# A change to a kernel

A Trainium2 kernel in Tile. Each change is traced through the code before it is run; then its result is given, and at the end why.

## The inputs

From the reference program:

~~~python
kernel_name = 'mk_cond_resid_d2_seqx_r8_66e575'
~~~

The reference program's inputs, by name, type and shape:

~~~text
x: float32 [8, 128, 512]
itok_B_0_15: int32 [8]
itok_Bx16_0_63: int32 [8, 16]
itok_B_207_1644: int32 [8]
L0_cond_weight: float32 [16, 512, 512]
L1_cond_Wq: float32 [4096, 512]
L1_cond_Wk: float32 [1024, 512]
L1_cond_Wv: float32 [1024, 512]
L1_cond_Wo: float32 [512, 4096]
L1_cond_q_norm_w: float32 [128]
L1_cond_k_norm_w: float32 [128]
L1_cond_k_cache: float32 [64, 32, 8, 128]
L1_cond_v_cache: float32 [64, 32, 8, 128]
~~~

## The kernel

This version passes the check below.

~~~python
import math
from contextlib import ExitStack
import numpy as np
import concourse.bass as bass
import concourse.tile as tile
from concourse import mybir
from concourse.masks import make_identity
from concourse._compat import with_exitstack
FP = mybir.dt.float32
FR = mybir.dt.float32r
BF = mybir.dt.bfloat16
I32 = mybir.dt.int32
AF = mybir.ActivationFunctionType
ALU = mybir.AluOpType
AX = mybir.AxisListType
PSUM = bass.MemoryType.PSUM
DRAM = bass.MemoryType.DRAM
P = 128
B = 8
S = 128
HID = 512
KC = HID // P
D = 128
H2 = D // 2
HQ, HK = 32, 8
REP = HQ // HK
PAGES, PSIZE, NPP = 64, 32, 16
L = NPP * PSIZE
LC = L // P
LA = L + S
NC = LA // P
NADAPT = 16
G = HK
WIN = (REP + 2) * D
THETA = 10000.0
EPS = 1e-6
SCALE = 1.0 / float(np.sqrt(D))
NEG = -1e30
TWO_PI_1 = 6.28125
TWO_PI_2 = math.floor((2 * math.pi - TWO_PI_1) * 2**20) / 2**20
TWO_PI_3 = 2 * math.pi - TWO_PI_1 - TWO_PI_2
ROUND = 1.5 * 2**23
PI_BELOW = 3.1415925
@with_exitstack
def lora_then_paged_attention(
    ctx: ExitStack,
    tc: tile.TileContext,
    x: bass.AP,
    x_t: bass.AP,
    adapter_ids: bass.AP,
    block_table: bass.AP,
    seqlens: bass.AP,
    lora_w: bass.AP,
    w_in: bass.AP,
    w_out: bass.AP,
    q_norm_w: bass.AP,
    k_norm_w: bass.AP,
    kv_cache: bass.AP,
    inv_freq: bass.AP,
    out: bass.AP,
):
    nc = tc.nc
    const = ctx.enter_context(tc.tile_pool(name="const", bufs=1))
    wts = ctx.enter_context(tc.tile_pool(name="wts", bufs=1))
    stage = ctx.enter_context(tc.tile_pool(name="stage", bufs=1))
    cache = ctx.enter_context(tc.tile_pool(name="cache", bufs=2))
    dram = ctx.enter_context(tc.tile_pool(name="dram", bufs=1, space=DRAM))
    ps_sc = ctx.enter_context(tc.tile_pool(name="ps_sc", bufs=2, space=PSUM))
    ps_tr = ctx.enter_context(tc.tile_pool(name="ps_tr", bufs=2, space=PSUM))
    ps_o = ctx.enter_context(tc.tile_pool(name="ps_o", bufs=1, space=PSUM))
    ps_mm = ctx.enter_context(tc.tile_pool(name="ps_mm", bufs=1, space=PSUM))
    ids_i = const.tile([1, B], I32, name="ids_i")
    nc.scalar.dma_start(out=ids_i, in_=adapter_ids.unsqueeze(0))
    bt_s = const.tile([1, B * NPP], I32, name="bt_s")
    nc.sync.dma_start(out=bt_s, in_=block_table.rearrange("b n -> (b n)").unsqueeze(0))
    acc = const.tile([P, B, HID], FP, name="acc")
    def split(hi, lo, src, hi_eng=None, lo_eng=None):
        (hi_eng or nc.scalar.copy)(hi, src)
        (lo_eng or nc.vector.tensor_tensor)(lo, src, hi.bitcast(FP), ALU.subtract)
    def products(psum, pairs):
        last = len(pairs) - 1
        for n, ((ah, al), (bh, bl)) in enumerate(pairs):
            nc.tensor.matmul(psum, lhsT=al, rhs=bh, start=(n == 0), stop=False)
            nc.tensor.matmul(psum, lhsT=ah, rhs=bl, start=False, stop=False)
            nc.tensor.matmul(psum, lhsT=ah, rhs=bh, start=False, stop=(n == last))
    kvs = [dram.tile([HK, NPP, 2, PSIZE * D], FP, name=f"kvs_{b}") for b in range(B)]
    def copy_page(b, j, eng):
        at = b * NPP + j
        page = eng.value_load(bt_s[0:1, at : at + 1], min_val=0, max_val=PAGES - 1)
        eng.dma_start(
            out=kvs[b][:, j],
            in_=kv_cache[bass.ds(page, 1)].rearrange("n h t f -> (n h) t f"),
        )
    raws = {}
    W = {}
    def load_in(g):
        raws["in", g] = stage.tile([P, KC, WIN], FP, tag="rin", name=f"rin_{g}")
        nc.sync.dma_start(out=raws["in", g], in_=w_in[g])
    def load_out(g):
        raws["out", g] = stage.tile([P, REP, HID], FP, tag="ro", name=f"ro_{g}")
        nc.sync.dma_start(out=raws["out", g], in_=w_out[g])
    def split_w(which, g, n):
        raw = raws[which, g][:, n, :]
        width = WIN if which == "in" else HID
        hi = wts.tile([P, width], FR, tag=f"{which}h{n}", name=f"{which}h_{g}_{n}")
        lo = wts.tile([P, width], FR, tag=f"{which}l{n}", name=f"{which}l_{g}_{n}")
        split(hi, lo, raw, lo_eng=(nc.gpsimd if n % 2 else nc.vector).tensor_tensor)
        W[which, n] = (hi, lo)
    x1s = [dram.tile([P, 2, KC, S], FP, name=f"x1s_{b}") for b in range(B)]
    first = {}
    def load_lora(b):
        wr = stage.tile([P, KC, HID], FP, tag="ro", name=f"lw_{b}")
        xt = stage.tile([P, KC, S], FP, tag="xt", name=f"xt_{b}")
        xn = stage.tile([P, HID], FP, tag="xn", name=f"xn_{b}")
        m = nc.scalar.value_load(ids_i[0:1, b : b + 1], min_val=0, max_val=NADAPT - 1)
        nc.scalar.dma_start(
            out=wr, in_=lora_w[bass.ds(m, 1)].rearrange("m p c o -> (m p) c o")
        )
        nc.scalar.dma_start(out=xt, in_=x_t[b])
        nc.scalar.dma_start(out=xn, in_=x[b])
        first[b] = (wr, xt, xn)
    def lora(b):
        wr, xt, xn = first.pop(b)
        xh = stage.tile([P, KC, S], FR, tag="xh", name=f"xh_{b}")
        xl = stage.tile([P, KC, S], FR, tag="xl", name=f"xl_{b}")
        split(xh, xl, xt)
        y = ps_mm.tile([P, HID], FP, tag="mm", name=f"y_{b}")
        for c in range(KC):
            wh = stage.tile([P, HID], FR, tag="lwh", bufs=2, name=f"lwh_{b}_{c}")
            wl = stage.tile([P, HID], FR, tag="lwl", bufs=2, name=f"lwl_{b}_{c}")
            split(wh, wl, wr[:, c], lo_eng=(nc.gpsimd if c % 2 else nc.vector).tensor_tensor)
            nc.tensor.matmul(y, lhsT=xl[:, c], rhs=wh, start=(c == 0), stop=False)
            nc.tensor.matmul(y, lhsT=xh[:, c], rhs=wl, start=False, stop=False)
            nc.tensor.matmul(y, lhsT=xh[:, c], rhs=wh, start=False, stop=(c == KC - 1))
            if c == 1:
                yield
        nc.vector.tensor_tensor(acc[:, b, :], y, xn, ALU.add)
        t = ps_tr.tile([P, 4, P], FP, tag="tr", name=f"x1t_{b}")
        for c in range(KC):
            nc.tensor.transpose(t[:, c, :], acc[:, b, c * P : (c + 1) * P], ident)
        x1 = cache.tile([P, 2, KC, S], FR, tag="x1", name=f"x1_{b}")
        split(x1[:, 0], x1[:, 1], t)
        nc.sync.dma_start(out=x1s[b], in_=x1.bitcast(FP))
        st[b].x1 = x1
        yield
    class Step:
        pass
    steps = [(g, b) for g in range(G) for b in range(B)]
    st = [Step() for _ in steps]
    load_lora(0)
    for j in range(NPP):
        copy_page(0, j, nc.sync)
    len_i = const.tile([P, B], I32, name="len_i")
    nc.scalar.dma_start(out=len_i, in_=seqlens.partition_broadcast(P))
    wn = const.tile([P, 2, D], FP, name="wn")
    nc.scalar.dma_start(out=wn[:, 0, :], in_=q_norm_w.partition_broadcast(P))
    nc.scalar.dma_start(out=wn[:, 1, :], in_=k_norm_w.partition_broadcast(P))
    ident = const.tile([P, P], FP, name="ident")
    make_identity(nc, ident)
    par = const.tile([P, 1], I32, name="par")
    nc.gpsimd.iota(par, pattern=[[0, 1]], base=0, channel_multiplier=1)
    CW = const.tile([P, 2, B, D], FP, name="CW")
    SW = const.tile([P, 2, B, D], FP, name="SW")
    mask = const.tile([P, B, LA], BF, name="mask")
    len_f = const.tile([P, B], FP, name="len_f")
    nc.vector.tensor_copy(len_f, len_i)
    with tc.tile_pool(name="rope", bufs=1) as rp:
        key_no = rp.tile([P, L], FP, name="key_no")
        nc.gpsimd.iota(
            key_no,
            pattern=[[1, L]],
            base=0,
            channel_multiplier=0,
            allow_small_or_imprecise_dtypes=True,
        )
        nc.gpsimd.memset(mask[:, :, L:LA], 0.0)
        for b in range(B):
            nc.vector.tensor_scalar(
                mask[:, b, 0:L], key_no, len_f[:, b : b + 1], NEG, ALU.is_ge, ALU.mult
            )
        ivf = rp.tile([P, H2], FP, name="ivf")
        nc.scalar.dma_start(out=ivf, in_=inv_freq.partition_broadcast(P))
        par_f = rp.tile([P, 1], FP, name="par_f")
        nc.vector.tensor_copy(par_f, par)
        pos = rp.tile([P, B], FP, name="pos")
        nc.vector.tensor_scalar(pos, len_f, par_f, None, ALU.add)
        ang = rp.tile([P, B, H2], FP, name="ang")
        nc.vector.tensor_tensor(
            ang,
            pos.unsqueeze(2).to_broadcast([P, B, H2]),
            ivf.unsqueeze(1).to_broadcast([P, B, H2]),
            ALU.mult,
        )
        turns = rp.tile([P, B, H2], FP, name="turns")
        nc.vector.tensor_scalar(turns, ang, 1.0 / (2 * math.pi), ROUND, ALU.mult, ALU.add)
        nc.vector.tensor_scalar(turns, turns, ROUND, None, ALU.subtract)
        for part in (TWO_PI_1, TWO_PI_2, TWO_PI_3):
            nc.vector.scalar_tensor_tensor(
                out=ang, in0=turns, scalar=-part, in1=ang, op0=ALU.mult, op1=ALU.add
            )
        nc.vector.tensor_scalar(ang, ang, PI_BELOW, -PI_BELOW, ALU.min, ALU.max)
        sin = rp.tile([P, B, H2], FP, name="sin")
        nc.scalar.activation(sin, ang, AF.Sin)
        cos = rp.tile([P, B, H2], FP, name="cos")
        nc.scalar.activation(cos, ang, AF.Abs)
        nc.vector.tensor_scalar(cos, cos, -1.0, math.pi / 2, ALU.mult, ALU.add)
        nc.scalar.activation(cos, cos, AF.Sin)
        for n in range(2):
            w1 = wn[:, n, 0:H2].unsqueeze(1).to_broadcast([P, B, H2])
            w2 = wn[:, n, H2:D].unsqueeze(1).to_broadcast([P, B, H2])
            nc.vector.tensor_tensor(CW[:, n, :, 0:H2], cos, w1, ALU.mult)
            nc.vector.tensor_tensor(CW[:, n, :, H2:D], cos, w2, ALU.mult)
            nc.vector.tensor_tensor(SW[:, n, :, H2:D], sin, w1, ALU.mult)
            nc.vector.tensor_tensor(SW[:, n, :, 0:H2], sin, w2, ALU.mult)
            nc.vector.tensor_scalar(SW[:, n, :, 0:H2], SW[:, n, :, 0:H2], -1.0, None, ALU.mult)
    mhalf = const.tile([P, REP + 1], FP, name="mhalf")
    nc.vector.memset(mhalf, -0.5)
    work = ctx.enter_context(tc.tile_pool(name="work", bufs=2))
    probs = ctx.enter_context(tc.tile_pool(name="probs", bufs=2 * REP))
    pts = ctx.enter_context(tc.tile_pool(name="pts", bufs=2))
    small = ctx.enter_context(tc.tile_pool(name="small", bufs=4))
    def load_cache(i):
        g, b = steps[i]
        s = st[i]
        s.kc = cache.tile([P, NPP, PSIZE], FP, tag="kc", name=f"kc_{i}")
        nc.sync.dma_start(
            out=s.kc, in_=kvs[b][g, :, 0].rearrange("n (d s) -> d n s", s=PSIZE)
        )
        s.vc = cache.tile([P, LC, D], FP, tag="vc", name=f"vc_{i}")
        v = kvs[b][g, :, 1].rearrange("(c q) (s d) -> q s c d", c=LC, s=PSIZE)
        for q in range(4):
            nc.sync.dma_start(out=s.vc[q * PSIZE : (q + 1) * PSIZE], in_=v[q])
    def rope(i, t, heads, table, dst, ss):
        g, b = steps[i]
        n = heads
        sq = work.tile([P, REP, D], FP, tag="sq", bufs=1, name=f"sq_{i}_{table}")
        nc.scalar.activation(sq[:, 0:n, :], t, AF.Square)
        nc.vector.tensor_tensor(
            dst, t, CW[:, table, b, :].unsqueeze(1).to_broadcast([P, n, D]), ALU.mult
        )
        sw = work.tile([P, REP, D], FP, tag="sw", bufs=1, name=f"sw_{i}_{table}")
        for lo, hi in ((0, H2), (H2, 0)):
            nc.vector.tensor_tensor(
                sw[:, 0:n, lo : lo + H2],
                t[:, :, hi : hi + H2],
                SW[:, table, b, lo : lo + H2].unsqueeze(1).to_broadcast([P, n, H2]),
                ALU.mult,
            )
        nc.gpsimd.tensor_tensor(dst, dst, sw[:, 0:n, :], ALU.add)
        nc.vector.tensor_reduce(ss, sq[:, 0:n, :], AX.X, ALU.add)
    def load_x1(i):
        if i < B:
            return
        s = st[i]
        s.x1 = cache.tile([P, 2, KC, S], FR, tag="x1", name=f"x1_{i}")
        nc.sync.dma_start(out=s.x1.bitcast(FP), in_=x1s[steps[i][1]])
    def x1_chunks(i, w):
        x1 = st[i].x1
        return [
            ((x1[:, 0, c, :], x1[:, 1, c, :]), tuple(t[:, w] for t in W["in", c]))
            for c in range(KC)
        ]
    def project_kv(i):
        g, b = steps[i]
        s = st[i]
        s.q = work.tile([P, REP + 1, D], FP, tag="q", bufs=1, name=f"q_{i}")
        s.ss = small.tile([P, REP + 1], FP, tag="ss", name=f"ss_{i}")
        s.kh = work.tile([P, LA], FR, tag="kh", name=f"kh_{i}")
        s.kl = work.tile([P, LA], FR, tag="kl", name=f"kl_{i}")
        s.nh = work.tile([P, D], FR, tag="nh", bufs=3, name=f"nh_{i}")
        s.nl = work.tile([P, D], FR, tag="nl", bufs=3, name=f"nl_{i}")
        y = ps_mm.tile([P, HID], FP, tag="mm", name=f"kv_{i}")
        products(y[:, 0 : 2 * D], x1_chunks(i, slice(REP * D, WIN)))
        t = y[:, 0:D].rearrange("p (h d) -> p h d", d=D)
        rope(i, t, 1, 1, s.q[:, REP : REP + 1, :], s.ss[:, REP : REP + 1])
        split(s.nh, s.nl, y[:, D : 2 * D])
    def project_q(i):
        g, b = steps[i]
        s = st[i]
        y = ps_mm.tile([P, HID], FP, tag="mm", name=f"pq_{i}")
        ch = x1_chunks(i, slice(0, REP * D))
        for n, c in enumerate(ch):
            (ah, al), (bh, bl) = c
            nc.tensor.matmul(y, lhsT=al, rhs=bh, start=(n == 0), stop=False)
            nc.tensor.matmul(y, lhsT=ah, rhs=bl, start=False, stop=False)
            nc.tensor.matmul(y, lhsT=ah, rhs=bh, start=False, stop=(n == KC - 1))
            if n == 1:
                yield
        t = y.rearrange("p (h d) -> p h d", d=D)
        rope(i, t, REP, 0, s.q[:, 0:REP, :], s.ss[:, 0:REP])
        s.rs = small.tile([P, REP + 1], FP, tag="rs", name=f"rs_{i}")
        nc.vector.tensor_scalar(s.ss, s.ss, 1.0 / D, EPS, ALU.mult, ALU.add)
        nc.gpsimd.tensor_tensor(s.rs, s.ss, mhalf, ALU.pow)
        s.qs = small.tile([P, REP], FP, tag="qs", name=f"qs_{i}")
        s.nqs = small.tile([P, REP], FP, tag="nqs", name=f"nqs_{i}")
        nc.vector.tensor_scalar(s.qs, s.rs[:, 0:REP], SCALE, None, ALU.mult)
        nc.vector.tensor_scalar(s.nqs, s.rs[:, 0:REP], -SCALE, None, ALU.mult)
        nc.gpsimd.tensor_scalar(
            s.q[:, REP, :], s.q[:, REP, :], s.rs[:, REP : REP + 1], 1.0, ALU.mult, ALU.mult
        )
        yield
    def split_values(i):
        s = st[i]
        s.vh = work.tile([P, LC, D], FR, tag="vh", name=f"vh_{i}")
        s.vl = work.tile([P, LC, D], FR, tag="vl", name=f"vl_{i}")
        split(s.vh, s.vl, s.vc, lo_eng=nc.gpsimd.tensor_tensor)
    def split_keys(i):
        s = st[i]
        split(
            s.kh[:, 0:L],
            s.kl[:, 0:L],
            s.kc.rearrange("p n s -> p (n s)"),
            lo_eng=nc.gpsimd.tensor_tensor,
        )
    def turn_qk(i):
        s = st[i]
        s.qh = work.tile([P, REP, S], FR, tag="qh", name=f"qh_{i}")
        s.ql = work.tile([P, REP, S], FR, tag="ql", name=f"ql_{i}")
        t = ps_tr.tile([P, 4, P], FP, tag="tr", name=f"qt_{i}")
        for h in range(REP):
            nc.tensor.transpose(t[:, h, :], s.q[:, h, :], ident)
        split(s.qh, s.ql, t)
        t = ps_tr.tile([P, 4, P], FP, tag="tr", name=f"kt_{i}")
        nc.tensor.transpose(t[:, 0, :], s.q[:, REP, :], ident)
        split(s.kh[:, L:LA], s.kl[:, L:LA], t[:, 0, :])
    HA = LA // 2
    def scores(i, r):
        g, b = steps[i]
        s = st[i]
        if r == 0:
            s.mx = small.tile([P, REP], FP, tag="mx", name=f"mx_{i}")
            s.nb = small.tile([P, REP], FP, tag="nb", name=f"nb_{i}")
            s.sm = small.tile([P, REP], FP, tag="sm", name=f"sm_{i}")
            s.rc = small.tile([P, REP], FP, tag="rc", name=f"rc_{i}")
            s.pr = []
        one = slice(r, r + 1)
        sc = ps_sc.tile([P, 2, 512], FP, tag="sc", name=f"sc_{i}_{r}")
        for n in range(2):
            keys = slice(n * HA, (n + 1) * HA)
            products(
                sc[:, n, 0:HA],
                [((s.qh[:, r, :], s.ql[:, r, :]), (s.kh[:, keys], s.kl[:, keys]))],
            )
        p = probs.tile([P, LA], FP, tag="p", name=f"p_{i}_{r}")
        nc.vector.tensor_tensor_reduce(
            out=p.rearrange("p (n k) -> p n k", n=2),
            in0=sc[:, :, 0:HA],
            in1=mask[:, b, :].rearrange("p (n k) -> p n k", n=2),
            scale=1.0,
            scalar=-3.0e38,
            op0=ALU.add,
            op1=ALU.max,
            accum_out=s.mx[:, one],
        )
        nc.vector.tensor_tensor(s.nb[:, one], s.mx[:, one], s.nqs[:, one], ALU.mult)
        nc.scalar.activation(
            p, p, AF.Exp, bias=s.nb[:, one], scale=s.qs[:, one], accum_out=s.sm[:, one]
        )
        nc.vector.reciprocal(s.rc[:, one], s.sm[:, one])
        nc.gpsimd.tensor_scalar(p, p, s.rc[:, one], 1.0, ALU.mult, ALU.mult)
        s.pr.append(p)
    def turn_p(i, c):
        s = st[i]
        if c == 0:
            s.pT = {}
            s.o = ps_o.tile([P, HID], FP, tag="mm", name=f"o_{i}")
        t = ps_tr.tile([P, 4, P], FP, tag="tr", name=f"pt_{i}_{c}")
        for r in range(REP):
            nc.tensor.transpose(t[:, r, :], s.pr[r][:, c * P : (c + 1) * P], ident)
        t = t.rearrange("p r q -> p (r q)")
        hi = pts.tile([P, REP * S], FR, tag="pth", name=f"pth_{i}_{c}")
        lo = pts.tile([P, REP * S], FR, tag="ptl", name=f"ptl_{i}_{c}")
        split(hi, lo, t)
        s.pT[c] = (hi, lo)
    def values(i, c):
        s = st[i]
        bh, bl = s.pT.pop(c)
        ah, al = (s.vh[:, c, :], s.vl[:, c, :]) if c < LC else (s.nh, s.nl)
        nc.tensor.matmul(s.o, lhsT=al, rhs=bh, start=(c == 0), stop=False)
        nc.tensor.matmul(s.o, lhsT=ah, rhs=bh, start=False, stop=False)
        nc.tensor.matmul(s.o, lhsT=ah, rhs=bl, start=False, stop=(c == NC - 1))
        if c == NC - 1:
            s.oh = work.tile([P, REP, S], FR, tag="oh", bufs=1, name=f"oh_{i}")
            s.ol = work.tile([P, REP, S], FR, tag="ol", bufs=1, name=f"ol_{i}")
            split(
                s.oh.rearrange("p r q -> p (r q)"), s.ol.rearrange("p r q -> p (r q)"), s.o
            )
    def output(i):
        g, b = steps[i]
        s = st[i]
        y = ps_mm.tile([P, HID], FP, tag="mm", name=f"out_{i}")
        for h in range(REP):
            ah, al = s.oh[:, h, :], s.ol[:, h, :]
            bh, bl = W["out", h]
            nc.tensor.matmul(y, lhsT=al, rhs=bh, start=(h == 0), stop=False)
            nc.tensor.matmul(y, lhsT=ah, rhs=bl, start=False, stop=False)
            nc.tensor.matmul(y, lhsT=ah, rhs=bh, start=False, stop=(h == REP - 1))
            if h == 1:
                yield
        if g < G - 1:
            nc.vector.tensor_tensor(acc[:, b, :], y, acc[:, b, :], ALU.add)
        else:
            r = work.tile([P, HID], FP, tag="r", bufs=1, name=f"r_{b}")
            nc.vector.tensor_tensor(r, y, acc[:, b, :], ALU.add)
            nc.sync.dma_start(out=out[b], in_=r)
        st[i] = None
        yield
    N = len(steps)
    def run(gen):
        for _ in gen:
            pass
    run(lora(0))
    load_in(0)
    load_lora(1)
    for c in range(KC):
        split_w("in", 0, c)
    for j in range(NPP):
        copy_page(1, j, nc.sync)
    load_cache(0)
    project_kv(0)
    run(project_q(0))
    run(lora(1))
    load_lora(2)
    for j in range(NPP):
        copy_page(2, j, nc.sync)
    load_cache(1)
    split_keys(0)
    turn_qk(0)
    project_kv(1)
    run(project_q(1))
    split_keys(1)
    turn_qk(1)
    run(lora(2))
    load_out(0)
    split_values(0)
    for h in range(REP):
        split_w("out", 0, h)
    for r in range(REP):
        scores(0, r)
    load_lora(3)
    for i, (g, b) in enumerate(steps):
        nxt, nn = i + 1 < N, i + 2 < N
        if b == 3 and g + 1 < G:
            load_in(g + 1)
        if b == 6 and g + 1 < G:
            load_out(g + 1)
        if i + 3 < B:
            for j in range(NPP):
                copy_page(i + 3, j, nc.sync)
        if nn:
            load_cache(i + 2)
        if i + 3 < N:
            load_x1(i + 3)
        first_layer = lora(i + 3) if i + 3 < B else iter(())
        proj = project_q(i + 2) if nn else iter(())
        outp = output(i - 1) if i else iter(())
        turn_p(i, 0)
        if nxt:
            split_values(i + 1)
        if nn:
            project_kv(i + 2)
        for c in range(NC):
            if c < 4 and nxt:
                scores(i + 1, c)
            if c + 1 < NC:
                turn_p(i, c + 1)
            values(i, c)
            if c in (0, 1):
                next(proj, None)
            if c in (2, 3):
                next(outp, None)
            if c in (3, 4):
                next(first_layer, None)
        if i + 4 < B:
            load_lora(i + 4)
        if b == B - 3 and g + 1 < G:
            for c in range(KC):
                split_w("in", g + 1, c)
        if b == 0 and g:
            for h in range(REP):
                split_w("out", g, h)
        if nn:
            split_keys(i + 2)
            turn_qk(i + 2)
    run(output(N - 1))
_OUT = ((B, S, HID), "float32")
def _inv_freq():
    e = np.arange(0, D, 2, dtype=np.float32) / np.float32(D)
    power = np.power(THETA, e.astype(np.float64)).astype(np.float32)
    return np.float32(1.0) / power
def _laid_out(inputs):
    a = {name: np.asarray(v) for name, v in inputs.items()}
    x = a["x"]
    lora = a["L0_cond_weight"].reshape(NADAPT, HID, KC, P)
    wq = a["L1_cond_Wq"].reshape(G, REP * D, KC, P)
    wk = a["L1_cond_Wk"].reshape(G, D, KC, P)
    wv = a["L1_cond_Wv"].reshape(G, D, KC, P)
    kv = np.stack(
        [
            a["L1_cond_k_cache"].transpose(0, 2, 3, 1).reshape(PAGES, HK, D * PSIZE),
            a["L1_cond_v_cache"].transpose(0, 2, 1, 3).reshape(PAGES, HK, PSIZE * D),
        ],
        axis=2,
    )
    laid = {
        "x": x,
        "x_t": x.reshape(B, S, KC, P).transpose(0, 3, 2, 1),
        "adapter_ids": a["itok_B_0_15"],
        "block_table": a["itok_Bx16_0_63"],
        "seqlens": a["itok_B_207_1644"],
        "lora_w": lora.transpose(0, 3, 2, 1),
        "w_in": np.concatenate([wq, wk, wv], axis=1).transpose(0, 3, 2, 1),
        "w_out": a["L1_cond_Wo"].reshape(HID, G, REP, D).transpose(1, 3, 2, 0),
        "q_norm_w": a["L1_cond_q_norm_w"],
        "k_norm_w": a["L1_cond_k_norm_w"],
        "kv_cache": kv,
        "inv_freq": _inv_freq(),
    }
    return {f"in_{name}_dram": np.ascontiguousarray(v) for name, v in laid.items()}
def kernel(**inputs):
    import concourse.bacc as bacc
    from concourse.bass_utils import run_bass_kernel_spmd
    nc = bacc.Bacc("TRN2", target_bir_lowering=False, num_devices=1)
    arrays = _laid_out(inputs)
    args = [
        nc.dram_tensor(name, a.shape, mybir.dt.from_np(a.dtype), kind="ExternalInput").ap()
        for name, a in arrays.items()
    ]
    shape, dtype = _OUT
    args.append(
        nc.dram_tensor("out_0_dram", shape, mybir.dt.from_np(np.dtype(dtype)), kind="ExternalOutput").ap()
    )
    with tile.TileContext(nc, schedule_with_timeline_sim=True) as tc:
        lora_then_paged_attention(tc, *args)
    r = run_bass_kernel_spmd(nc, [arrays], core_ids=[0])
    return r.results[0]["out_0_dram"]
~~~

## The check

Each version is built for the chip and then run in the instruction-level simulator with its race detector on. The run must end, and the outputs must be finite and agree with the reference within bounds. A version can fail by a data race, a semaphore race, a deadlock, NaN or inf, wrong values, a read of memory that it has not written, or a refusal by the build. The simulator fills memory that was never written with NaN and refuses most reads of bytes that still belong to an earlier tile. Tile gives a tile its slot at its first write; tiles of one tag take their slots in the order in which the code first writes them, while other ready work may be reordered; a deadlock over slots is found when the kernel is built. The race detector takes semaphore waits and drains, with what follows from them, as order. Queue order serves between TensorE's matmuls and transposes, except in the row-tile case below; on another engine it does not order a compute instruction's write after an earlier compute instruction's read, whatever the distance. It also counts as data races, when nothing orders them, two engines on one PSUM bank and 32-partition quadrant, reads included; two matmuls from different row tiles of one tiling mode into one bank and quadrant; and two Pool instructions in which different Q7 cores both read or both write the same 16 partitions, the cores being counted from each operand's start partition. A wait on an engine's compute instruction covers its earlier compute instructions. Most reads of SBUF or PSUM bytes last written under another tensor's name are refused, padding included.

## Change 1, to the kernel above

~~~diff
--- before.py
+++ after.py
@@ -31,7 +31,11 @@
 NC = LA // P
 NADAPT = 16
 G = HK
-WIN = (REP + 2) * D
+WQK = (REP + 1) * D
+WIN = WQK + D
+Q, R = 4, 32
+X = LA // Q
+ND = 2
 THETA = 10000.0
 EPS = 1e-6
 SCALE = 1.0 / float(np.sqrt(D))
@@ -106,7 +110,14 @@
         lo = wts.tile([P, width], FR, tag=f"{which}l{n}", name=f"{which}l_{g}_{n}")
         split(hi, lo, raw, lo_eng=(nc.gpsimd if n % 2 else nc.vector).tensor_tensor)
         W[which, n] = (hi, lo)
-    x1s = [dram.tile([P, 2, KC, S], FP, name=f"x1s_{b}") for b in range(B)]
+    CX = 2 * KC * S
+    cs = [dram.tile([P, CX + 4 * D], FP, name=f"cs_{b}") for b in range(B)]
+    def constants(i):
+        s = st[i]
+        t = cache.tile([P, CX + 4 * D], FR, tag="cs", name=f"cs_{i}")
+        s.x1 = t[:, 0:CX].rearrange("p (h c s) -> p h c s", h=2, c=KC)
+        s.tab = t[:, CX:].bitcast(FP).rearrange("p (t n d) -> p t n d", t=2, n=2)
+        return t
     first = {}
     def load_lora(b):
         wr = stage.tile([P, KC, HID], FP, tag="ro", name=f"lw_{b}")
@@ -121,13 +132,12 @@
         first[b] = (wr, xt, xn)
     def lora(b):
         wr, xt, xn = first.pop(b)
-        xh = stage.tile([P, KC, S], FR, tag="xh", name=f"xh_{b}")
-        xl = stage.tile([P, KC, S], FR, tag="xl", name=f"xl_{b}")
+        parts = stage.tile([P, 6, HID], FP, tag="rin", name=f"lp_{b}").bitcast(FR)
+        xh, xl = (parts[:, n].rearrange("p (c s) -> p c s", c=KC) for n in (4, 5))
         split(xh, xl, xt)
         y = ps_mm.tile([P, HID], FP, tag="mm", name=f"y_{b}")
         for c in range(KC):
-            wh = stage.tile([P, HID], FR, tag="lwh", bufs=2, name=f"lwh_{b}_{c}")
-            wl = stage.tile([P, HID], FR, tag="lwl", bufs=2, name=f"lwl_{b}_{c}")
+            wh, wl = parts[:, c % 2], parts[:, 2 + c % 2]
             split(wh, wl, wr[:, c], lo_eng=(nc.gpsimd if c % 2 else nc.vector).tensor_tensor)
             nc.tensor.matmul(y, lhsT=xl[:, c], rhs=wh, start=(c == 0), stop=False)
             nc.tensor.matmul(y, lhsT=xh[:, c], rhs=wl, start=False, stop=False)
@@ -138,10 +148,10 @@
         t = ps_tr.tile([P, 4, P], FP, tag="tr", name=f"x1t_{b}")
         for c in range(KC):
             nc.tensor.transpose(t[:, c, :], acc[:, b, c * P : (c + 1) * P], ident)
-        x1 = cache.tile([P, 2, KC, S], FR, tag="x1", name=f"x1_{b}")
-        split(x1[:, 0], x1[:, 1], t)
-        nc.sync.dma_start(out=x1s[b], in_=x1.bitcast(FP))
-        st[b].x1 = x1
+        at = constants(b)
+        split(st[b].x1[:, 0], st[b].x1[:, 1], t)
+        nc.sync.dma_start(out=cs[b][:, 0:CX], in_=at[:, 0:CX].bitcast(FP))
+        nc.sync.dma_start(out=at[:, CX:].bitcast(FP), in_=cs[b][:, CX:])
         yield
     class Step:
         pass
@@ -159,12 +169,11 @@
     make_identity(nc, ident)
     par = const.tile([P, 1], I32, name="par")
     nc.gpsimd.iota(par, pattern=[[0, 1]], base=0, channel_multiplier=1)
-    CW = const.tile([P, 2, B, D], FP, name="CW")
-    SW = const.tile([P, 2, B, D], FP, name="SW")
     mask = const.tile([P, B, LA], BF, name="mask")
     len_f = const.tile([P, B], FP, name="len_f")
     nc.vector.tensor_copy(len_f, len_i)
     with tc.tile_pool(name="rope", bufs=1) as rp:
+        tab = rp.tile([P, B, 2, 2, D], FP, name="tab")
         key_no = rp.tile([P, L], FP, name="key_no")
         nc.gpsimd.iota(
             key_no,
@@ -173,10 +182,16 @@
             channel_multiplier=0,
             allow_small_or_imprecise_dtypes=True,
         )
-        nc.gpsimd.memset(mask[:, :, L:LA], 0.0)
+        quads = mask.rearrange("p b (a x) -> p b a x", x=X)
+        nc.gpsimd.memset(quads[:, :, :, P:X], 0.0)
         for b in range(B):
             nc.vector.tensor_scalar(
-                mask[:, b, 0:L], key_no, len_f[:, b : b + 1], NEG, ALU.is_ge, ALU.mult
+                quads[:, b, :, 0:P],
+                key_no.rearrange("p (a x) -> p a x", x=P),
+                len_f[:, b : b + 1],
+                NEG,
+                ALU.is_ge,
+                ALU.mult,
             )
         ivf = rp.tile([P, H2], FP, name="ivf")
         nc.scalar.dma_start(out=ivf, in_=inv_freq.partition_broadcast(P))
@@ -208,17 +223,24 @@
         for n in range(2):
             w1 = wn[:, n, 0:H2].unsqueeze(1).to_broadcast([P, B, H2])
             w2 = wn[:, n, H2:D].unsqueeze(1).to_broadcast([P, B, H2])
-            nc.vector.tensor_tensor(CW[:, n, :, 0:H2], cos, w1, ALU.mult)
-            nc.vector.tensor_tensor(CW[:, n, :, H2:D], cos, w2, ALU.mult)
-            nc.vector.tensor_tensor(SW[:, n, :, H2:D], sin, w1, ALU.mult)
-            nc.vector.tensor_tensor(SW[:, n, :, 0:H2], sin, w2, ALU.mult)
-            nc.vector.tensor_scalar(SW[:, n, :, 0:H2], SW[:, n, :, 0:H2], -1.0, None, ALU.mult)
+            nc.vector.tensor_tensor(tab[:, :, 0, n, 0:H2], cos, w1, ALU.mult)
+            nc.vector.tensor_tensor(tab[:, :, 0, n, H2:D], cos, w2, ALU.mult)
+            nc.vector.tensor_tensor(tab[:, :, 1, n, H2:D], sin, w1, ALU.mult)
+            nc.vector.tensor_tensor(tab[:, :, 1, n, 0:H2], sin, w2, ALU.mult)
+        nc.vector.tensor_scalar(
+            tab[:, :, 1, :, 0:H2], tab[:, :, 1, :, 0:H2], -1.0, None, ALU.mult
+        )
+        for b in range(B):
+            nc.sync.dma_start(
+                out=cs[b][:, CX:], in_=tab[:, b].rearrange("p t n d -> p (t n d)")
+            )
     mhalf = const.tile([P, REP + 1], FP, name="mhalf")
     nc.vector.memset(mhalf, -0.5)
     work = ctx.enter_context(tc.tile_pool(name="work", bufs=2))
-    probs = ctx.enter_context(tc.tile_pool(name="probs", bufs=2 * REP))
+    probs = ctx.enter_context(tc.tile_pool(name="probs", bufs=2))
     pts = ctx.enter_context(tc.tile_pool(name="pts", bufs=2))
     small = ctx.enter_context(tc.tile_pool(name="small", bufs=4))
+    turned = ctx.enter_context(tc.tile_pool(name="turned", bufs=3, space=DRAM))
     def load_cache(i):
         g, b = steps[i]
         s = st[i]
@@ -227,76 +249,74 @@
             out=s.kc, in_=kvs[b][g, :, 0].rearrange("n (d s) -> d n s", s=PSIZE)
         )
         s.vc = cache.tile([P, LC, D], FP, tag="vc", name=f"vc_{i}")
-        v = kvs[b][g, :, 1].rearrange("(c q) (s d) -> q s c d", c=LC, s=PSIZE)
-        for q in range(4):
-            nc.sync.dma_start(out=s.vc[q * PSIZE : (q + 1) * PSIZE], in_=v[q])
-    def rope(i, t, heads, table, dst, ss):
-        g, b = steps[i]
-        n = heads
-        sq = work.tile([P, REP, D], FP, tag="sq", bufs=1, name=f"sq_{i}_{table}")
-        nc.scalar.activation(sq[:, 0:n, :], t, AF.Square)
-        nc.vector.tensor_tensor(
-            dst, t, CW[:, table, b, :].unsqueeze(1).to_broadcast([P, n, D]), ALU.mult
-        )
-        sw = work.tile([P, REP, D], FP, tag="sw", bufs=1, name=f"sw_{i}_{table}")
-        for lo, hi in ((0, H2), (H2, 0)):
-            nc.vector.tensor_tensor(
-                sw[:, 0:n, lo : lo + H2],
-                t[:, :, hi : hi + H2],
-                SW[:, table, b, lo : lo + H2].unsqueeze(1).to_broadcast([P, n, H2]),
-                ALU.mult,
+        for a in range(Q):
+            nc.sync.dma_start(
+                out=s.vc[a * R : (a + 1) * R],
+                in_=kvs[b][g, 4 * a : 4 * a + 4, 1].rearrange("c (s d) -> s c d", s=PSIZE),
             )
-        nc.gpsimd.tensor_tensor(dst, dst, sw[:, 0:n, :], ALU.add)
-        nc.vector.tensor_reduce(ss, sq[:, 0:n, :], AX.X, ALU.add)
-    def load_x1(i):
-        if i < B:
-            return
-        s = st[i]
-        s.x1 = cache.tile([P, 2, KC, S], FR, tag="x1", name=f"x1_{i}")
-        nc.sync.dma_start(out=s.x1.bitcast(FP), in_=x1s[steps[i][1]])
-    def x1_chunks(i, w):
-        x1 = st[i].x1
-        return [
-            ((x1[:, 0, c, :], x1[:, 1, c, :]), tuple(t[:, w] for t in W["in", c]))
-            for c in range(KC)
-        ]
-    def project_kv(i):
-        g, b = steps[i]
-        s = st[i]
-        s.q = work.tile([P, REP + 1, D], FP, tag="q", bufs=1, name=f"q_{i}")
-        s.ss = small.tile([P, REP + 1], FP, tag="ss", name=f"ss_{i}")
-        s.kh = work.tile([P, LA], FR, tag="kh", name=f"kh_{i}")
-        s.kl = work.tile([P, LA], FR, tag="kl", name=f"kl_{i}")
+    def turn(t, src, name):
+        d = turned.tile([P, Q * X], FP, tag="d", name=f"d_{name}")
+        nc.sync.dma_start(out=d, in_=src)
+        z = work.tile([P, Q, X], FP, tag="z", name=f"z_{name}")
+        runs = d.rearrange("(t i) (a x) -> a i t x", i=R, x=X)
+        for a in range(Q):
+            nc.sync.dma_start(out=z[a * R : (a + 1) * R], in_=runs[a])
+        nc.vector.transpose(
+            t.rearrange("p n (t i) -> p t n i", i=R),
+            z.rearrange("p t (n j) -> p t n j", j=R),
+        )
+    def load_constants(i):
+        if i >= B:
+            nc.sync.dma_start(out=constants(i).bitcast(FP), in_=cs[steps[i][1]])
+    def project(i):
+        s = st[i]
+        s.q = work.tile([P, Q, REP + 1, R], FP, tag="q", bufs=1, name=f"q_{i}")
+        s.kh = work.tile([P, Q, X], FR, tag="kh", name=f"kh_{i}")
+        s.kl = work.tile([P, Q, X], FR, tag="kl", name=f"kl_{i}")
         s.nh = work.tile([P, D], FR, tag="nh", bufs=3, name=f"nh_{i}")
         s.nl = work.tile([P, D], FR, tag="nl", bufs=3, name=f"nl_{i}")
-        y = ps_mm.tile([P, HID], FP, tag="mm", name=f"kv_{i}")
-        products(y[:, 0 : 2 * D], x1_chunks(i, slice(REP * D, WIN)))
-        t = y[:, 0:D].rearrange("p (h d) -> p h d", d=D)
-        rope(i, t, 1, 1, s.q[:, REP : REP + 1, :], s.ss[:, REP : REP + 1])
-        split(s.nh, s.nl, y[:, D : 2 * D])
-    def project_q(i):
-        g, b = steps[i]
-        s = st[i]
-        y = ps_mm.tile([P, HID], FP, tag="mm", name=f"pq_{i}")
-        ch = x1_chunks(i, slice(0, REP * D))
-        for n, c in enumerate(ch):
-            (ah, al), (bh, bl) = c
-            nc.tensor.matmul(y, lhsT=al, rhs=bh, start=(n == 0), stop=False)
-            nc.tensor.matmul(y, lhsT=ah, rhs=bl, start=False, stop=False)
-            nc.tensor.matmul(y, lhsT=ah, rhs=bh, start=False, stop=(n == KC - 1))
-            if n == 1:
-                yield
-        t = y.rearrange("p (h d) -> p h d", d=D)
-        rope(i, t, REP, 0, s.q[:, 0:REP, :], s.ss[:, 0:REP])
+        sq = work.tile([P, Q, REP + 1, R], FP, tag="sq", bufs=1, name=f"sq_{i}")
+        sw = work.tile([P, Q, REP + 1, R], FP, tag="sw", bufs=1, name=f"sw_{i}")
+        C = s.tab[:, 0].rearrange("p n (a j) -> p n a j", j=R)
+        T = s.tab[:, 1].rearrange("p n (a j) -> p n a j", j=R)
+        for half in range(2):
+            lo, width = (WQK // 2, WQK // 2 + D) if half == 0 else (0, WQK // 2)
+            y = ps_mm.tile([P, HID], FP, tag="mm", name=f"pq_{i}_{half}")
+            y = y[:, 0:width]
+            cols = slice(lo, lo + width)
+            products(
+                y,
+                [
+                    ((s.x1[:, 0, c, :], s.x1[:, 1, c, :]), tuple(t[:, cols] for t in W["in", c]))
+                    for c in range(KC)
+                ],
+            )
+            t = y[:, 0 : WQK // 2].rearrange("p (a h j) -> p a h j", a=2, j=R)
+            mine, other = (slice(2, 4), slice(0, 2)) if half == 0 else (slice(0, 2), slice(2, 4))
+            nc.scalar.activation(sq[:, mine], t, AF.Square)
+            for dst, tb, at in ((s.q, C, mine), (sw, T, other)):
+                nc.vector.tensor_tensor(
+                    dst[:, at, 0:REP],
+                    t[:, :, 0:REP],
+                    tb[:, 0, at].unsqueeze(2).to_broadcast([P, 2, REP, R]),
+                    ALU.mult,
+                )
+                nc.vector.tensor_tensor(dst[:, at, REP], t[:, :, REP], tb[:, 1, at], ALU.mult)
+            if half == 0:
+                split(s.nh, s.nl, y[:, WQK // 2 :])
+            yield
+        nc.gpsimd.tensor_tensor(s.q, s.q, sw, ALU.add)
+        ss = small.tile([P, REP + 1], FP, tag="ss", name=f"ss_{i}")
+        nc.vector.tensor_reduce(ss, sq.rearrange("p a h j -> p h a j"), AX.XY, ALU.add)
         s.rs = small.tile([P, REP + 1], FP, tag="rs", name=f"rs_{i}")
-        nc.vector.tensor_scalar(s.ss, s.ss, 1.0 / D, EPS, ALU.mult, ALU.add)
-        nc.gpsimd.tensor_tensor(s.rs, s.ss, mhalf, ALU.pow)
+        nc.vector.tensor_scalar(ss, ss, 1.0 / D, EPS, ALU.mult, ALU.add)
+        nc.gpsimd.tensor_tensor(s.rs, ss, mhalf, ALU.pow)
         s.qs = small.tile([P, REP], FP, tag="qs", name=f"qs_{i}")
         s.nqs = small.tile([P, REP], FP, tag="nqs", name=f"nqs_{i}")
         nc.vector.tensor_scalar(s.qs, s.rs[:, 0:REP], SCALE, None, ALU.mult)
         nc.vector.tensor_scalar(s.nqs, s.rs[:, 0:REP], -SCALE, None, ALU.mult)
         nc.gpsimd.tensor_scalar(
-            s.q[:, REP, :], s.q[:, REP, :], s.rs[:, REP : REP + 1], 1.0, ALU.mult, ALU.mult
+            s.q[:, :, REP], s.q[:, :, REP], s.rs[:, REP : REP + 1], 1.0, ALU.mult, ALU.mult
         )
         yield
     def split_values(i):
@@ -307,22 +327,20 @@
     def split_keys(i):
         s = st[i]
         split(
-            s.kh[:, 0:L],
-            s.kl[:, 0:L],
-            s.kc.rearrange("p n s -> p (n s)"),
+            s.kh[:, :, 0:P],
+            s.kl[:, :, 0:P],
+            s.kc.rearrange("p (a n) s -> p a (n s)", a=Q),
             lo_eng=nc.gpsimd.tensor_tensor,
         )
     def turn_qk(i):
         s = st[i]
         s.qh = work.tile([P, REP, S], FR, tag="qh", name=f"qh_{i}")
         s.ql = work.tile([P, REP, S], FR, tag="ql", name=f"ql_{i}")
-        t = ps_tr.tile([P, 4, P], FP, tag="tr", name=f"qt_{i}")
-        for h in range(REP):
-            nc.tensor.transpose(t[:, h, :], s.q[:, h, :], ident)
-        split(s.qh, s.ql, t)
-        t = ps_tr.tile([P, 4, P], FP, tag="tr", name=f"kt_{i}")
-        nc.tensor.transpose(t[:, 0, :], s.q[:, REP, :], ident)
-        split(s.kh[:, L:LA], s.kl[:, L:LA], t[:, 0, :])
+        t = work.tile([P, REP + 1, S], FP, tag="t", name=f"qt_{i}")
+        turn(t, s.q.rearrange("p a h j -> p (a h j)"), f"q_{i}")
+        split(s.qh, s.ql, t[:, 0:REP], lo_eng=nc.gpsimd.tensor_tensor)
+        new = t[:, REP].rearrange("p (a x) -> p a x", a=Q)
+        split(s.kh[:, :, P:X], s.kl[:, :, P:X], new)
     HA = LA // 2
     def scores(i, r):
         g, b = steps[i]
@@ -336,14 +354,19 @@
         one = slice(r, r + 1)
         sc = ps_sc.tile([P, 2, 512], FP, tag="sc", name=f"sc_{i}_{r}")
         for n in range(2):
-            keys = slice(n * HA, (n + 1) * HA)
+            a = slice(2 * n, 2 * n + 2)
             products(
                 sc[:, n, 0:HA],
-                [((s.qh[:, r, :], s.ql[:, r, :]), (s.kh[:, keys], s.kl[:, keys]))],
+                [
+                    (
+                        (s.qh[:, r, :], s.ql[:, r, :]),
+                        tuple(t[:, a].rearrange("p a x -> p (a x)") for t in (s.kh, s.kl)),
+                    )
+                ],
             )
-        p = probs.tile([P, LA], FP, tag="p", name=f"p_{i}_{r}")
+        u = probs.tile([P, LA], FP, tag="pd" if r < ND else "u", bufs=2 if r < ND else 1, name=f"u_{i}_{r}")
         nc.vector.tensor_tensor_reduce(
-            out=p.rearrange("p (n k) -> p n k", n=2),
+            out=u.rearrange("p (n k) -> p n k", n=2),
             in0=sc[:, :, 0:HA],
             in1=mask[:, b, :].rearrange("p (n k) -> p n k", n=2),
             scale=1.0,
@@ -353,38 +376,53 @@
             accum_out=s.mx[:, one],
         )
         nc.vector.tensor_tensor(s.nb[:, one], s.mx[:, one], s.nqs[:, one], ALU.mult)
+        p = u
+        if r >= ND:
+            p = probs.tile([P, LA], FP, tag="p", bufs=4, name=f"p_{i}_{r}")
         nc.scalar.activation(
-            p, p, AF.Exp, bias=s.nb[:, one], scale=s.qs[:, one], accum_out=s.sm[:, one]
+            p if r < ND else p.rearrange("p (c a j) -> p a c j", a=Q, j=R),
+            u if r < ND else u.rearrange("p (a c j) -> p a c j", a=Q, j=R),
+            AF.Exp,
+            bias=s.nb[:, one],
+            scale=s.qs[:, one],
+            accum_out=s.sm[:, one],
         )
         nc.vector.reciprocal(s.rc[:, one], s.sm[:, one])
         nc.gpsimd.tensor_scalar(p, p, s.rc[:, one], 1.0, ALU.mult, ALU.mult)
+        if r < ND:
+            if r == 0:
+                s.pdh = pts.tile([P, NC, ND, S], FR, tag="pdh", name=f"pdh_{i}")
+                s.pdl = pts.tile([P, NC, ND, S], FR, tag="pdl", name=f"pdl_{i}")
+            t = work.tile([P, NC, S], FP, tag="t", name=f"pt_{i}_{r}")
+            turn(t, p, f"p_{i}_{r}")
+            split(s.pdh[:, :, r], s.pdl[:, :, r], t, lo_eng=nc.gpsimd.tensor_tensor)
         s.pr.append(p)
     def turn_p(i, c):
         s = st[i]
         if c == 0:
             s.pT = {}
-            s.o = ps_o.tile([P, HID], FP, tag="mm", name=f"o_{i}")
+            s.o = ps_o.tile([P, REP, S], FP, tag="mm", name=f"o_{i}")
         t = ps_tr.tile([P, 4, P], FP, tag="tr", name=f"pt_{i}_{c}")
-        for r in range(REP):
-            nc.tensor.transpose(t[:, r, :], s.pr[r][:, c * P : (c + 1) * P], ident)
-        t = t.rearrange("p r q -> p (r q)")
-        hi = pts.tile([P, REP * S], FR, tag="pth", name=f"pth_{i}_{c}")
-        lo = pts.tile([P, REP * S], FR, tag="ptl", name=f"ptl_{i}_{c}")
-        split(hi, lo, t)
+        for r in range(ND, REP):
+            nc.tensor.transpose(t[:, r - ND, :], s.pr[r][:, c * P : (c + 1) * P], ident)
+        hi = pts.tile([P, REP - ND, S], FR, tag="pth", name=f"pth_{i}_{c}")
+        lo = pts.tile([P, REP - ND, S], FR, tag="ptl", name=f"ptl_{i}_{c}")
+        split(hi, lo, t[:, 0 : REP - ND])
         s.pT[c] = (hi, lo)
     def values(i, c):
         s = st[i]
-        bh, bl = s.pT.pop(c)
         ah, al = (s.vh[:, c, :], s.vl[:, c, :]) if c < LC else (s.nh, s.nl)
-        nc.tensor.matmul(s.o, lhsT=al, rhs=bh, start=(c == 0), stop=False)
-        nc.tensor.matmul(s.o, lhsT=ah, rhs=bh, start=False, stop=False)
-        nc.tensor.matmul(s.o, lhsT=ah, rhs=bl, start=False, stop=(c == NC - 1))
+        for o, (bh, bl) in (
+            (s.o[:, 0:ND], (s.pdh[:, c], s.pdl[:, c])),
+            (s.o[:, ND:REP], s.pT.pop(c)),
+        ):
+            nc.tensor.matmul(o, lhsT=al, rhs=bh, start=(c == 0), stop=False)
+            nc.tensor.matmul(o, lhsT=ah, rhs=bl, start=False, stop=False)
+            nc.tensor.matmul(o, lhsT=ah, rhs=bh, start=False, stop=(c == NC - 1))
         if c == NC - 1:
             s.oh = work.tile([P, REP, S], FR, tag="oh", bufs=1, name=f"oh_{i}")
             s.ol = work.tile([P, REP, S], FR, tag="ol", bufs=1, name=f"ol_{i}")
-            split(
-                s.oh.rearrange("p r q -> p (r q)"), s.ol.rearrange("p r q -> p (r q)"), s.o
-            )
+            split(s.oh, s.ol, s.o)
     def output(i):
         g, b = steps[i]
         s = st[i]
@@ -417,19 +455,17 @@
     for j in range(NPP):
         copy_page(1, j, nc.sync)
     load_cache(0)
-    project_kv(0)
-    run(project_q(0))
+    run(project(0))
+    turn_qk(0)
     run(lora(1))
     load_lora(2)
     for j in range(NPP):
         copy_page(2, j, nc.sync)
     load_cache(1)
     split_keys(0)
-    turn_qk(0)
-    project_kv(1)
-    run(project_q(1))
+    run(project(1))
+    turn_qk(1)
     split_keys(1)
-    turn_qk(1)
     run(lora(2))
     load_out(0)
     split_values(0)
@@ -450,15 +486,14 @@
         if nn:
             load_cache(i + 2)
         if i + 3 < N:
-            load_x1(i + 3)
+            load_constants(i + 3)
         first_layer = lora(i + 3) if i + 3 < B else iter(())
-        proj = project_q(i + 2) if nn else iter(())
+        proj = project(i + 2) if nn else iter(())
         outp = output(i - 1) if i else iter(())
         turn_p(i, 0)
         if nxt:
             split_values(i + 1)
-        if nn:
-            project_kv(i + 2)
+        next(proj, None)
         for c in range(NC):
             if c < 4 and nxt:
                 scores(i + 1, c)
@@ -467,6 +502,8 @@
             values(i, c)
             if c in (0, 1):
                 next(proj, None)
+                if c == 1 and nn:
+                    turn_qk(i + 2)
             if c in (2, 3):
                 next(outp, None)
             if c in (3, 4):
@@ -481,7 +518,6 @@
                 split_w("out", g, h)
         if nn:
             split_keys(i + 2)
-            turn_qk(i + 2)
     run(output(N - 1))
 _OUT = ((B, S, HID), "float32")
 def _inv_freq():
@@ -492,8 +528,9 @@
     a = {name: np.asarray(v) for name, v in inputs.items()}
     x = a["x"]
     lora = a["L0_cond_weight"].reshape(NADAPT, HID, KC, P)
-    wq = a["L1_cond_Wq"].reshape(G, REP * D, KC, P)
-    wk = a["L1_cond_Wk"].reshape(G, D, KC, P)
+    wq = a["L1_cond_Wq"].reshape(G, REP, Q, R, KC, P)
+    wk = a["L1_cond_Wk"].reshape(G, 1, Q, R, KC, P)
+    wqk = np.concatenate([wq, wk], axis=1).transpose(0, 2, 1, 3, 4, 5).reshape(G, WQK, KC, P)
     wv = a["L1_cond_Wv"].reshape(G, D, KC, P)
     kv = np.stack(
         [
@@ -509,7 +546,7 @@
         "block_table": a["itok_Bx16_0_63"],
         "seqlens": a["itok_B_207_1644"],
         "lora_w": lora.transpose(0, 3, 2, 1),
-        "w_in": np.concatenate([wq, wk, wv], axis=1).transpose(0, 3, 2, 1),
+        "w_in": np.concatenate([wqk, wv], axis=1).transpose(0, 3, 2, 1),
         "w_out": a["L1_cond_Wo"].reshape(HID, G, REP, D).transpose(1, 3, 2, 0),
         "q_norm_w": a["L1_cond_q_norm_w"],
         "k_norm_w": a["L1_cond_k_norm_w"],
~~~

### Trace

1. The diff, in order.
   - Constants: WQK=640, WIN=768, Q=4, R=32, X=160, ND=2.
   - x1s becomes DRAM `cs` of 1536 columns; `constants(i)` makes tag "cs" (2 slots).
   - `lora`: tags xh, xl, lwh and lwl go; one `parts` tile `[P, 6, HID]` takes stage tag "rin".
   - `lora` tail: stores x1 to `cs` and loads the rope tables from it.
   - Mask and rope tables: `quads` layout; `tab` in the rope pool, stored by eight DMAs.
   - probs: tags pd (2), u (1), p (4). New DRAM tag "d" (3).
   - `turn`: DRAM bounce, tile z, 32×32 VectorE transpose.
   - `project`: replaces `project_kv` and `project_q`, in two halves.
   - `split_keys`, `turn_qk`, `scores`: permuted key layout; heads 0 and 1 are turned through DRAM.
   - `turn_p`, `values`: two matmul groups inside `s.o`.
   - Schedule: `turn_qk` moves to c == 1. Host: weight columns are permuted.

2. Space, in bytes per partition.
   - const: acc 16384, mask 10240, wn 1024, bt_s 512, ident 512, five small tiles at 32 each: 28832.
   - wts: 24576+16384=40960. stage: 12288+8192+2048+2048=24576. cache: 4096+4096+12288=20480.
   - work: q, sq, sw 7680; kh, kl 10240; nh, nl 3072; z, t 10240; vh, vl 8192; qh, ql 8192; oh, ol 4096; r 2048: 53760.
   - probs 5120+2560+10240=17920. pts 20480+4096=24576. small: eight tags × 4 × 32 = 1024.
   - The sum is 212128. The Trainium skill's SBUF page gives about 208 KiB usable, about 212,800, so about 700 bytes remain. The rope pool closes before work opens, and its 16 KiB `tab` lies under that peak. Space closes.

3. Shapes in `turn`. q flattens to 4·5·32=640 = Q·X, the width of `d`. `runs` is (a, i, t, x) = (4, 32, 4, 160), and each `runs[a]` fits 32 partitions of z. Both transpose operands are [128, 4, 5, 32]. Partition 32a+i of z holds row 32t+i, column 160a+x. Transposing each 32×32 block gives t[32a+j, n, 32t+i] = src[32t+i, 160a+32n+j]. For q, (a, n=h, j) makes partition 32a+j, the head dimension d. Correct.

4. Key order. Quad a holds cache keys 128a..128a+127 and then new keys 32a..32a+31, and the mask has the same layout. For a transposed head, chunk n holds position 32n+j of each quad. With n<4 and partition 32a+j, that is page 4a+n, token j; `s.vc` puts page 4a+c, token j at partition 32a+j, column c. Chunk 4 holds new key 32a+j, matching nh. For heads 2 and 3, the Exp output view writes p as (c a j), the same order. It closes.

5. Table reads. `at[:, CX:]` is loaded from `cs[b][:, CX:]`, which the rope block stores before `run(lora(0))` in program order. For i ≥ 8, `load_constants` reads all 1536 columns; both parts were stored under `cs_b`. No unwritten bytes.

6. `values`: s.o is 4·128·4 = 2048 bytes, one bank. At c=0 heads 0 and 1 issue `start=(c == 0)`, then two adds; then heads 2 and 3 issue their own start. Does that second start disturb the first group? The Trainium skill's PSUM page says first_mm clears the bits of the whole 2 KiB bank over the written quadrants. So at c=1 the matmul `lhsT=al, rhs=bh` on heads 0 and 1 finds clear bits and overwrites. On a chip, chunk 0 is lost for those heads: finite wrong values.

7. Tag "rin", stage pool with bufs=1. Sizes agree: 6·512 = 4·768 = 3072 elements. The users in order of first write begin lp_0, rin_0, lp_1, lp_2. In the prologue, rin_0 is read by `split_w("in", 0, c)` before lp_1, with fresh wts slots, so that part moves. Main loop: i=0 has lp_3, i=1 has lp_4, i=2 has lp_5, each released after its own matmuls.

8. Trip i=3 (g=0, b=3). `if b == 3 and g + 1 < G: load_in(g + 1)` writes rin_1 at the top of the trip, taking the slot after lp_5. In the same trip `first_layer = lora(6)` first advances at c=3, where `split(xh, xl, xt)` first writes lp_6. That needs rin_1 released. Who reads rin_1? Only `split_w("in", 1, c)`, at `b == B - 3`, the end of trip i=5.

9. Can those splits run early, before lora(6)? Each writes hi and lo under tags inh0..inh3 and inl0..inl3 in wts, bufs=1. Their slots hold group 0's weights until the last readers finish. Group 0 covers steps 0..7, and `project(i + 2)` runs step 6 in trip 4 and step 7 in trip 5, both reading `W["in", c]` of group 0, both earlier in the code than the split. So inh_1_0 waits for project(6) and project(7).

10. project(6) has lhsT `s.x1`, which for i<B comes from `constants(b)` filled inside lora(6), after its y matmuls read lp_6. The ring:
    - lp_6 waits for rin_1's release;
    - rin_1's release waits for the group 1 splits;
    - those wait for the group 0 weight slots;
    - those wait for project(6);
    - project(6) waits for lora(6);
    - lora(6) waits for lp_6.

    Could reordering free it? Tiles of one tag are first written in code order, so lp_6 cannot pass rin_1, nor inh_1_0 displace inh_0_0. In the old code lora had its own xh, xl, lwh and lwl tags, so lora(6) and lora(7) did not need this slot. No link is broken.

11. Other tags, briefly. "cs", two slots: cs_6 in trip 3 needs cs_4, last read by project(4) in trip 2. Tag "t" has its reads right after each turn. "u" frees at its Exp. "pd" frees at its DRAM store. No second ring shows.

12. Forecast: two faults are certain in the lines. The lost chunk in `s.o` would show only if the kernel ran. The slot ring between "rin" and the group 0 input weights is independent of timing and is met when slots are assigned during the build, so a deadlock should come first.

Verdict before the run: it deadlocks (chance of passing: 2 in 100).

### Result

The version deadlocked.

~~~text
DeadlockException: Deadlock detected!
Tile xt_7_2926 (needed by I-2938, InstDMACopy from kernel.py::130) is waiting for a slot of tag 'xt' of pool 'stage' (bufs=1); all of that tag's slots are held by xt_6_2464.
Tile lp_6_2880 (needed by I-2881, InstTensorCopy from kernel.py::82) is waiting for a slot of tag 'rin' of pool 'stage' (bufs=1); all of that tag's slots are held by rin_1_2480.
Tile lw_7_2925 (needed by I-2937, InstDMACopy from kernel.py::127) is waiting for a slot of tag 'ro' of pool 'stage' (bufs=1); all of that tag's slots are held by lw_6_2463.
Tile xn_7_2927 (needed by I-2939, InstDMACopy from kernel.py::131) is waiting for a slot of tag 'xn' of pool 'stage' (bufs=1); all of that tag's slots are held by xn_6_2465.
Tile inh_1_0_3637 (needed by I-3639, InstTensorCopy from kernel.py::82) is waiting for a slot of tag 'inh0' of pool 'wts' (bufs=1); all of that tag's slots are held by inh_0_0_414.
Tile inh_1_1_3641 (needed by I-3643, InstTensorCopy from kernel.py::82) is waiting for a slot of tag 'inh1' of pool 'wts' (bufs=1); all of that tag's slots are held by inh_0_1_418.
Tile inh_1_2_3645 (needed by I-3647, InstTensorCopy from kernel.py::82) is waiting for a slot of tag 'inh2' of pool 'wts' (bufs=1); all of that tag's slots are held by inh_0_2_422.
Tile inh_1_3_3649 (needed by I-3651, InstTensorCopy from kernel.py::82) is waiting for a slot of tag 'inh3' of pool 'wts' (bufs=1); all of that tag's slots are held by inh_0_3_426.
Tile vh_6_3404 (needed by I-3406, InstTensorCopy from kernel.py::82) is waiting for a slot of tag 'vh' of pool 'work' (bufs=2); all of that tag's slots are held by vh_4_2657, vh_5_3117.
Tile vc_8_3659 (needed by I-3660, InstDMACopy from kernel.py::253) is waiting for a slot of tag 'vc' of pool 'cache' (bufs=2); all of that tag's slots are held by vc_6_3104, vc_7_3389.
[cut]
~~~

## Trying a fix

Step 10 found this ring: lp_6 waits for tag rin, held by rin_1, while inh_1_0 to inh_1_3 wait behind inh_0_0 to inh_0_3. The repair here loads rin_1 after lora(7). The clearing of step 6 is mended too: one zeroing precedes both groups.

~~~diff
--- before.py
+++ after.py
@@ -403,4 +403,5 @@
             s.pT = {}
             s.o = ps_o.tile([P, REP, S], FP, tag="mm", name=f"o_{i}")
+            nc.vector.memset(s.o, 0.0)
         t = ps_tr.tile([P, 4, P], FP, tag="tr", name=f"pt_{i}_{c}")
         for r in range(ND, REP):
@@ -417,5 +418,5 @@
             (s.o[:, ND:REP], s.pT.pop(c)),
         ):
-            nc.tensor.matmul(o, lhsT=al, rhs=bh, start=(c == 0), stop=False)
+            nc.tensor.matmul(o, lhsT=al, rhs=bh, start=False, stop=False)
             nc.tensor.matmul(o, lhsT=ah, rhs=bl, start=False, stop=False)
             nc.tensor.matmul(o, lhsT=ah, rhs=bh, start=False, stop=(c == NC - 1))
@@ -477,5 +478,5 @@
     for i, (g, b) in enumerate(steps):
         nxt, nn = i + 1 < N, i + 2 < N
-        if b == 3 and g + 1 < G:
+        if b == 5 and g + 1 < G:
             load_in(g + 1)
         if b == 6 and g + 1 < G:
~~~

At b == 5 the load follows lp_7, whose readers end in trip 4, and still precedes its splits in trip 5. Both value groups then add onto zeros or overwrite them, in either order, and no start clears the other's bits. No tile is added, so the space total stays. The remaining risk is a hidden fault in the DRAM turns, the four-dimensional transposes or the tight margin of about 700 bytes. Chance of passing: 72 in 100.

The patched version stopped with an error in the simulator.

~~~text
RuntimeError: I-1358: start=False matmul into o_0_1281 outside an open accumulation group in that PSUM bank (none started, already stopped, or the data belongs to another group): missing start=True?
~~~

### A second try, on top of the first

The slot ring is gone: the version built and ran up to I-1358. The patch fell short at its second point. The message refuses a start=False matmul into o_0_1281 because no open accumulation group covers it. The patch had replaced start=(c == 0) by a memset, so neither head pair opened one, and the check does not count a VectorE write as a start. Restoring both starts in s.o would bring back the clearing of step 6, and one shared start and stop would rest on the order of two head pairs on disjoint columns. Each pair therefore needs its own bank and group. PSUM holds 8 banks: sc 4, tr 2, o 1, mm 1. Two value tiles take one more, so ps_tr gives up one buffer.

~~~diff
--- before.py
+++ after.py
@@ -71,5 +71,5 @@
     dram = ctx.enter_context(tc.tile_pool(name="dram", bufs=1, space=DRAM))
     ps_sc = ctx.enter_context(tc.tile_pool(name="ps_sc", bufs=2, space=PSUM))
-    ps_tr = ctx.enter_context(tc.tile_pool(name="ps_tr", bufs=2, space=PSUM))
+    ps_tr = ctx.enter_context(tc.tile_pool(name="ps_tr", bufs=1, space=PSUM))
     ps_o = ctx.enter_context(tc.tile_pool(name="ps_o", bufs=1, space=PSUM))
     ps_mm = ctx.enter_context(tc.tile_pool(name="ps_mm", bufs=1, space=PSUM))
@@ -402,6 +402,6 @@
         if c == 0:
             s.pT = {}
-            s.o = ps_o.tile([P, REP, S], FP, tag="mm", name=f"o_{i}")
-            nc.vector.memset(s.o, 0.0)
+            s.od = ps_o.tile([P, ND, S], FP, tag="od", name=f"od_{i}")
+            s.o = ps_o.tile([P, REP - ND, S], FP, tag="mm", name=f"o_{i}")
         t = ps_tr.tile([P, 4, P], FP, tag="tr", name=f"pt_{i}_{c}")
         for r in range(ND, REP):
@@ -415,8 +415,8 @@
         ah, al = (s.vh[:, c, :], s.vl[:, c, :]) if c < LC else (s.nh, s.nl)
         for o, (bh, bl) in (
-            (s.o[:, 0:ND], (s.pdh[:, c], s.pdl[:, c])),
-            (s.o[:, ND:REP], s.pT.pop(c)),
+            (s.od, (s.pdh[:, c], s.pdl[:, c])),
+            (s.o, s.pT.pop(c)),
         ):
-            nc.tensor.matmul(o, lhsT=al, rhs=bh, start=False, stop=False)
+            nc.tensor.matmul(o, lhsT=al, rhs=bh, start=(c == 0), stop=False)
             nc.tensor.matmul(o, lhsT=ah, rhs=bl, start=False, stop=False)
             nc.tensor.matmul(o, lhsT=ah, rhs=bh, start=False, stop=(c == NC - 1))
@@ -424,5 +424,6 @@
             s.oh = work.tile([P, REP, S], FR, tag="oh", bufs=1, name=f"oh_{i}")
             s.ol = work.tile([P, REP, S], FR, tag="ol", bufs=1, name=f"ol_{i}")
-            split(s.oh, s.ol, s.o)
+            split(s.oh[:, 0:ND], s.ol[:, 0:ND], s.od)
+            split(s.oh[:, ND:REP], s.ol[:, ND:REP], s.o)
     def output(i):
         g, b = steps[i]
~~~

Each head pair now opens and closes its own group in a bank of its own, so no start clears foreign bits and no add lacks an open group. The banks sum to 4 + 1 + 2 + 1 = 8. Every tr tile is consumed by its split before the next one in the code, so one buffer closes no ring. The simulator had got past the first DRAM turns; a hidden wrong value or race later on remains possible. Chance of passing: 85 in 100.

The patched version passed the check.

The run confirms that the later load and the separate banks together build, end and agree with the reference; the patched version was not run on a chip. It cures the slot ring. The separate value banks remove the second start's clearing, but no run showed that fault alone, so the bank change is not proven by itself. The patch gives up `ps_tr`'s second buffer and two trips of weight prefetch. The second try says that each pair "needs its own bank"; that is too strict. A start on only the first matmul issued into `s.o`, with a stop on only the last, would also keep the sums: the other pair's first matmul would find its bits clear and overwrite, and matmuls complete in program order.

## Why change 1 failed

The check states that tiles of one tag are first written in code order, so a later tile of a single-slot tag waits for the earlier one's release. Before the change, the split parts of `lora` had their own tags, which kept them clear of the prefetch of `rin`. For PSUM, the Trainium skill's page says a start clears a whole bank's bits over the written quadrants; one matmul group per bank protected `s.o` before.

On a chip. The build stops while the instructions are being ordered, so no program exists and nothing reaches a chip.

The trace in hindsight. Steps 8 to 10 decided it, and the lines of the deadlock message on lp_6 and on inh_1_0 to inh_1_3 bear them out. Recounting gave 212128 bytes in step 2 and trips 3, 4 and 5 in steps 8 and 9.

The second fault, of step 6, was never shown by a run: the failing version stopped in the build, and the first try had already removed both starts. It rests on the PSUM rule above. The refusal of I-1358 is about the first try's own `start=False` without an open group. It is a refusal by the simulator: on trn2, zeroing the region and giving no matmul a start yields the right sums, because adding onto zero and overwriting agree. The patched version does not have the step 6 fault, since `s.od` and `s.o` lie in separate banks.

To carry over. When a tile is moved into a tag that other tiles use, list the tag's first writes in code order. For each tile, check whether its release needs work that depends on a later tile of the same tag that must wait for its slot.
